# A change to a kernel

A Trainium2 kernel in raw Bass. Each change is traced through the code before it is run; then its result is given, and at the end why.

## The inputs

From the reference program:

~~~python
kernel_name = 'mk_xattn_ffn_d1_seqx_r4_b34ea5'
~~~

The reference program's inputs, by name, type and shape:

~~~text
x: float32 [8, 256, 256]
ctx_1024: float32 [8, 77, 256]
L0_xattn_ln_gamma: float32 [256]
L0_xattn_ln_beta: float32 [256]
L0_xattn_w_q: float32 [256, 1024]
L0_xattn_w_kv: float32 [256, 2048]
L0_xattn_w_out: float32 [1024, 256]
L0_xattn_b_out: float32 [256]
L0_xattn_gate: float32 [1]
L0_ffn_w_gate: int32 [768, 256]
L0_ffn_w_up: int32 [768, 256]
L0_ffn_w_down: int32 [256, 768]
~~~

## The kernel

This version passes the check below. Parts that the changes do not touch are left out, as marked.

~~~python
from contextlib import ExitStack
import concourse.bass as bass
from concourse import mybir
F32 = mybir.dt.float32
F32R = mybir.dt.float32r
I32 = mybir.dt.int32
ACT = mybir.ActivationFunctionType
ALU = mybir.AluOpType
AXIS_X = mybir.AxisListType.X
P = 128
BANK = 512
HEADS = 16
EPS = 1e-5
RSQRT_SEED = 0x5F3759DF
HOISTED = 2
PE_ORDER = "T0 S2 T1 X1T S3 V0 XT G0 G1 T2 G2 S0 T3 G3 G4 V1 G5 S1 O0 O1 D0 D1".split()
DVE_ORDER = "LN1 M2 LN Z2 X1 M3 O0 H0 Z3 H1 H2 M0 H3 H4 O1 H5 M1 Z0 Z1 R0 R1 AG Y0 Y1".split()
ACT_ORDER = "Ta C0 C1 X1 E2 O0 X t0 E3 Tb t1 h0 t2 C2 h1 C3 t3 h2 E0 t4 O1 h3 t5 h4 h5 E1".split()
POOL_ORDER = "P2 Ta X P3 h0 B h1 h2 h3 Tb h4 h5 P0 P1".split()
SP_ORDER = "LN RES V OUT".split()
PE_START = "v0 v2 v1 XT v3 v4 v5 FL S0 v6 S1 v7 v8 v9".split()
ACT_START = "Ta X v3 v2 v1 v5 v4 Tb v6 E0 E1 WO".split()
DVE_START = "F0 LN v0 F2 B0 F1 B2 B1 BC BR M0 M1 Z0 v7 v8 v9 Z1".split()
POOL_START = "XS Ta X Tb P0 P1 WO".split()
ACT_TS = "1 3 4 6 7".split()
WARM_UP = (8, 12, 18, 6)
STATS_PER_JOB = 2
EXACT = 4096.0
QUANT = 1.0 / 127.0
def xattn_ffn_kernel(nc, x, ctx_in, ln_gamma, ln_beta, w_q, w_kv, w_out, b_out, gate,
                     w_gate, w_up, w_down, out):
    B, S, D = x.shape
    K = ctx_in.shape[1]
    INNER = w_q.shape[1]
    DH = INNER // HEADS
    HID = w_gate.shape[0]
    DC = D // P
    NT = S // P
    IC = INNER // P
    FC = HID // P
    HK = HEADS * K
    HG = HEADS // 2
    HB = HG // 2
    CR = B * K
    RC = (CR + P - 1) // P
    HALF = B // 2
    HC = HALF * K
    SCALE = DH ** -0.5
    NU = 2 * NT
    GK = HG * K
    BK = HB * K
    Q = NT * P
    WP = 4
    VS = 4
    LN_STEPS = 2 + 9
    X_STEPS = 4 + 12
# ... lines 57 to 60 left out
    v_scratch = nc.dram_tensor("v_scratch", (CR, INNER), F32, kind="Internal").ap()
    whole, weights_in, parts_in, before_loop = ExitStack(), ExitStack(), ExitStack(), ExitStack()
    with whole:
        def sem(name):
            return whole.enter_context(nc.semaphore(name))
        def sb(name, shape, dt=F32, where=whole):
            return where.enter_context(nc.sbuf_tensor(name, shape, dt))
# ... lines 68 to 74 left out
        tgate = sb("tgate", [P, 1])
# ... lines 76 to 115 left out
        xn = sb("xn", [P, DC, Q])
        xn_hi = sb("xn_hi", [P, DC, Q], F32R)
        xn_lo = sb("xn_lo", [P, DC, Q], F32R)
        probs = sb("probs", [P, NU, GK])
        top = sb("top", [P, NU, HG])
# ... lines 121 to 134 left out
        x2_hi = sb("x2_hi", [P, DC, Q], F32R)
        x2_lo = sb("x2_lo", [P, DC, Q], F32R)
# ... lines 137 to 146 left out
        tmp = sb("tmp", [P, NT])
        spare = sb("spare", [P, 1])
        ps = whole.enter_context(nc.psum_tensor("ps", [P, 8, BANK], F32))
        ps_s = ps[:, 0:4, :].rearrange("p (u r) n -> p u r n", u=2)
        ps_p = ps[:, 4:6, :]
        ps_m = ps[:, 6:8, :]
        s_in = {n: sem(f"in_{n}") for n in "ctx wq wv wo wg wu wd small".split()}
        s_wk = [sem(f"in_wk_{i}") for i in range(WP)]
        s_xs = [sem(f"x_for_stats_{i}") for i in range(2)]
# ... lines 156 to 170 left out
        scores_done, pt_done, pv_done = sem("scores_done"), sem("pt_done"), sem("pv_done")
        xt_done, x2t_done, gu_done = sem("xt_done"), sem("x2t_done"), sem("gu_done")
        down_done, proj_done = sem("down_done"), sem("proj_done")
        max_done, sub_done, sum_done, rec_done = sem("max_done"), sem("sub_done"), sem("sum_done"), sem("rec_done")
        olo_done, x2lo_done, gated, hid_done = sem("olo_done"), sem("x2lo_done"), sem("gated"), sem("hid_done")
# ... lines 176 to 178 left out
        xhat_done, y_done = sem("xhat_done"), sem("y_done")
        exp_done, pt_copied, ohi_done = sem("exp_done"), sem("pt_copied"), sem("ohi_done")
        thi_done, tanh_done, hhi_done = sem("thi_done"), sem("tanh_done"), sem("hhi_done")
        x2hi_done, xn_done, xnhi_done = sem("x2hi_done"), sem("xn_done"), sem("xnhi_done")
        probs_done, tlo_done, hlo_done = sem("probs_done"), sem("tlo_done"), sem("hlo_done")
        xres_biased, xnlo_done = sem("xres_biased"), sem("xnlo_done")
        shared = [n for n in PE_ORDER if n in ("X1T", "XT", "G0", "G1", "G2", "G3", "G4", "G5", "D0", "D1", "O0", "O1")]
        bank = {n: i % 2 for i, n in enumerate(shared)}
        def last_user(b, name):
            at = shared.index(name) - 2
            while at >= 0:
                n, k = shared[at], int(shared[at][1]) if shared[at][1].isdigit() else 0
                if n == "XT" and not (isinstance(b, int) and b >= B - 1):
                    return xn_done, DC * (b + 2)
                if n[0] == "O" and not (isinstance(b, int) and b == B):
                    return x1_done, NT * b + k + 1
                if isinstance(b, int) and b == 0 and n in stand_in:
                    return s_dve, by_dve[stand_in[n]]
                if not (isinstance(b, int) and b == 0):
                    if n == "X1T":
                        return x2lo_done, b
                    if n[0] == "G":
                        return hid_done, FC * (b - 1) + k + 1
                    if n[0] == "D":
                        return y_done, NT * (b - 1) + k + 1
                at -= 2
            return None
        def wait(eng, s, value):
            if isinstance(value, int) and value <= 0:
                return
            eng.wait_ge(s, value)
# ... lines 210 to 218 left out
        stand_in = {n: first_f + i for i, n in enumerate(m for m in PE_ORDER if m == "X1T" or m[0] in "GD")}
        copied_at = {"X1" if n == "X1T" else ("H" if n[0] == "G" else "Y") + n[1]: m for n, m in stand_in.items()}
        jobs += [(w, f) for w in ("wg", "wu", "wd") for f in range(FC // 2)]
        other = 6 + 1 - bank["XT"]
        def banks_of(n):
            j = jobs[n]
            if j[0] == "ctx":
                return [j[1]]
            if j[0] == "k":
                at = 2 * ((j[1] + 1) % 3)
                return [at, at + 1]
            if j[0] == "wq":
                return [6 + j[1] % 2]
            if j[0] == "t":
                at = 2 * ((n - first_t) % 4)
                return [at, at + 1]
            if j[0] == "v":
                return [(4, 5, other)[(n - first_v) % 3]]
            return [6 + bank[{m: n for n, m in stand_in.items()}[n]]]
        def job_of(token):
            if token[0] == "v":
                return first_v + int(token[1:])
        act_t = {first_t + i for i in range(4 * IC) if str(i % 8) in ACT_TS}
        both = [n for n in range(first_t)]
# ... lines 243 to 248 left out
        holder, before = {}, []
# ... lines 250 to 252 left out
        def evacuated(eng, n):
            if n in by_act:
                eng.wait_ge(s_act, by_act[n])
            if n in by_dve:
                eng.wait_ge(s_dve, by_dve[n])
        turn_parity = [0]
        def residual_of(b, ago=0):
            return stream[:, (turn_parity[0] + ago) % 2]
        def last(b):
            return isinstance(b, int) and b == B
        def gate_up_psum(b, f):
            return ps[:, f, :] if last(b) else ps_m[:, bank[f"G{f}"], :]
        def rows(r):
            return min(P, CR - r * P)
        def psum_of(n):
            j, b = jobs[n], banks_of(n)[0]
            if j[0] == "ctx":
                return ps[:, b, 0:DC * P].rearrange("p (c r) -> p c r", c=DC)[:, :, 0:rows(j[1])]
            if j[0] == "v":
                return ps[0:rows(j[1]), b, :]
            if j[0] == "k":
                return ps[:, b:b + 2, 0:HC]
            if j[0] == "t":
                return ps[:, b:b + 2, 0:HC].rearrange("p e (b k) -> p e b k", k=K)
            return ps[:, b, :].rearrange("p (c r) -> p c r", c=2)
        def target(n):
            j = jobs[n]
            if j[0] == "v":
                return v_out[0:rows(j[1]), j[1] % VS, j[2] * BANK:(j[2] + 1) * BANK]
            if j[0] == "wg":
                return wg_t[:, :, j[1] * 2 * P:(j[1] + 1) * 2 * P]
            if j[0] == "wu":
                return wu_t[:, :, j[1] * 2 * P:(j[1] + 1) * 2 * P]
            if j[0] == "wd":
                return wd_t[:, 2 * j[1]:2 * j[1] + 2, :]
            return t_all[:, j[3], j[2] * HALF:(j[2] + 1) * HALF,
                         2 * j[1] * K:2 * (j[1] + 1) * K].rearrange("p b (e k) -> p e b k", e=2)
        def parts(n):
            j = jobs[n]
            if j[0] == "ctx":
                cols = slice(j[1] * P, j[1] * P + rows(j[1]))
                return [(psum_of(n), ct_hi[:, :, cols], ct_lo[:, :, cols])]
            if j[0] == "k":
                return [(psum_of(n), kt_hi[:, j[1], :].rearrange("p (n c) -> p n c", n=2),
                         kt_lo[:, j[1], :].rearrange("p (n c) -> p n c", n=2))]
            pairs = slice(2 * j[1], 2 * j[1] + 2)
            return [(psum_of(n), wqt_hi[:, pairs, :], wqt_lo[:, pairs, :])]
        def rsqrt(step, r, v, half, tmp):
            tt = nc.gpsimd.tensor_tensor
            n = v.shape[1]
            step(tt(half, v, consts[:, 1, 0:n], ALU.mult))
            step(nc.gpsimd.tensor_scalar(r.bitcast(I32), v.bitcast(I32), -0.5, RSQRT_SEED, ALU.mult, ALU.add))
            for _ in range(3):
                step(tt(tmp, r, r, ALU.mult))
                step(tt(tmp, tmp, half, ALU.mult))
                step(tt(tmp, tmp, consts[:, 2, 0:n], ALU.add))
                step(tt(r, tmp, r, ALU.mult))
        def start(order, stages):
            for name in order:
                part, fn, *args = stages.get(name, (None, None))
                if part == "start":
                    fn(*args)
                elif part == "next":
                    fn(0, *args)
                else:
                    stages["job"](job_of(name))
        def batches(eng, order, stages):
            def body(b, now=True, ffn=True, nxt=True, parity=1):
                turn_parity[0] = b % 2 if isinstance(b, int) else parity
                for name in order:
                    part, fn, *args = stages[name]
                    if part == "now" and now:
                        fn(b, *args)
                    if part == "ffn" and ffn:
                        fn(b, *args)
                    if part == "ffn" and not ffn and "fill" in stages:
                        stages["fill"](name)
                    if part == "next" and nxt:
                        fn(b + 1, *args)
            body(0, ffn=False)
            for b in range(1, B - 1):
                body(b)
            body(B - 1, nxt=False)
            body(B, now=False, nxt=False)
        block = whole.enter_context(nc.Block())
        @block.sync
        def _(sp):
            def weights_in_place(i):
                for f in range(FC // 2):
                    evacuated(sp, first_f + i * FC // 2 + f)
                sp.dma_start((wg, wu, wd)[i][:].bitcast(F32), (wg_t, wu_t, wd_t)[i][:]).then_inc(s_wf[i], 16)
            def load_res(b):
                if isinstance(b, int) and b == 0:
                    sp.wait_ge(s_job, last_v + 1)
                if isinstance(b, int) and b == 1:
                    sp.wait_ge(s_wf[0], 16)
                if not (isinstance(b, int) and b < 2):
                    sp.wait_ge(y_out, 16 * (b - 1))
                sp.dma_start(residual_of(b), x_dram[:, b]).then_inc(xres_in, 16)
            def load_ln(n):
                wait(sp, xhat_done, NT * n)
                sp.dma_start(x_ln[:], x_dram[:, n]).then_inc(xln_in, 16)
            def store(b):
                sp.wait_ge(y_done, NT * b)
                sp.dma_start(out_dram[:, b - 1], residual_of(b, 1)).then_inc(y_out, 16)
            def load_v(n):
                if isinstance(n, int) and n == 1:
                    weights_in_place(0)
                    weights_in_place(1)
                    sp.wait_ge(s_vrest, 16 * (RC - 1))
                wait(sp, pv_done, NU * n)
                sp.dma_start(v[:], v_scratch.rearrange("(b k) n -> b k n", k=K)[n]).then_inc(v_in, 16)
                if isinstance(n, int) and n == 1:
                    weights_in_place(2)
            sp.dma_start(ctx_raw[:, 0:RC - 1, :],
                         ctx_rows[0:(RC - 1) * P, :].rearrange("(r p) d -> p r d", p=P)).then_inc(s_in["ctx"], 16)
            sp.dma_start(ctx_raw[0:rows(RC - 1), RC - 1, :], ctx_rows[(RC - 1) * P:CR, :]).then_inc(s_in["ctx"], 16)
            w_kv_rows = w_kv.rearrange("(c p) n -> p c n", p=P)
            for i in range(WP):
                cols = slice(i * INNER // WP, (i + 1) * INNER // WP)
                sp.dma_start(wk_raw[:, :, cols], w_kv_rows[:, :, cols]).then_inc(s_wk[i], 16)
                if i == 0:
                    sp.dma_start(wq_raw[:], w_q.rearrange("(c p) n -> p c n", p=P)).then_inc(s_in["wq"], 16)
            sp.dma_start(wv_raw[:], w_kv_rows[:, :, INNER:2 * INNER]).then_inc(s_in["wv"], 16)
            for name, raw, w in (("wg", wg_raw, w_gate), ("wu", wu_raw, w_up), ("wd", wd_raw, w_down)):
                sp.dma_start(raw[:].bitcast(I32), w.rearrange("(r p) n -> p r n", p=P)).then_inc(s_in[name], 16)
            for b in range(B - 1, -1, -1):
                if b < B - 2:
                    sp.wait_ge(s_stat, NT * (B - 2 - b))
                sp.dma_start((x_hat if b % 2 else x_ln)[:], x_dram[:, b]).then_inc(xln_in if b == 0 else s_xs[b % 2], 16)
            sp.wait_ge(s_job, last_t + 1)
            sp.dma_start(wo_raw[:], w_out.rearrange("(i p) n -> p i n", p=P)).then_inc(s_in["wo"], 16)
            for r in range(RC):
                for n in range(2):
                    evacuated(sp, first_v + 2 * r + n)
                sp.dma_start(v_scratch[r * P:r * P + rows(r), :],
                             v_out[0:rows(r), r % VS, :]).then_inc(s_vfirst if r == 0 else s_vrest, 16)
                if r == 1:
                    sp.wait_ge(s_vfirst, 16)
                    load_v(0)
            batches(sp, SP_ORDER, {"RES": ("now", load_res), "LN": ("next", load_ln),
                                   "OUT": ("ffn", store), "V": ("next", load_v)})
            sp.wait_ge(y_out, 16 * B)
        @block.tensor
        def _(pe):
# ... lines 398 to 471 left out
            def warm_up(at, times):
                for _ in range(times):
                    mm(ps[:, at, 0:P], ident[:], ident[:], start=True, stop=True)
            def transpose_largest():
                pe.wait_ge(s_row, 1)
                evacuated(pe, last_t - 2)
                nc.tensor.transpose(ps[0:1, 3, 0:P], largest_row[:], ident[:]).then_inc(s_rows, 1)
# ... lines 479 to 485 left out
            def claim(b, name):
                if isinstance(b, int) and b < 0:
                    return
                user = last_user(b, name)
                if user:
                    pe.wait_ge(*user)
            def scores(b, u):
# ... lines 493 to 495 left out
                    pe.wait_ge(xnlo_done, b + 1)
                if t == 0:
                    pe.wait_ge(tlo_done, 2 * b + g + 1)
                wait(pe, sub_done, NU * b + u - 1)
                if isinstance(b, int) and b == 0 and u == 1:
                    pe.wait_ge(s_flag, 1)
                qs = slice(t * P, (t + 1) * P)
                for r in range(2):
                    o = ps_s[:, u % 2, r, 0:BK]
                    cols = slice((g * HG + r * HB) * K, (g * HG + (r + 1) * HB) * K)
                    for c in range(DC):
                        mm(o, xn_hi[:, c, qs], t_hi[:, c, cols], start=c == 0, stop=False)
                        mm(o, xn_hi[:, c, qs], t_lo[:, c, cols], start=False, stop=False)
                        ins = mm(o, xn_lo[:, c, qs], t_hi[:, c, cols], start=False, stop=c == DC - 1)
                ins.then_inc(scores_done, 1)
            def transpose_probs(b, g, t):
                u = NT * g + t
                pe.wait_ge(probs_done, NU * b + u + 1)
                if isinstance(b, int) and b == 0 and u == 0:
                    for n in range(last_v - 2, last_v + 1):
                        evacuated(pe, n)
                for q in range(2):
                    m = 2 * t + q
                    if m < 2:
                        wait(pe, olo_done, NU * b + 2 * g + m - 1)
                    else:
                        pe.wait_ge(pt_copied, 8 * b + 4 * g + m - 1)
                    for h in range(HB):
                        hh = q * HB + h
                        ins = nc.tensor.transpose(ps_p[0:K, m % 2, h * P:(h + 1) * P],
                                                  probs[:, u, hh * K:(hh + 1) * K], ident[:])
                    ins.then_inc(pt_done, 1)
            def values(b, g):
                pe.wait_ge(pt_copied, 8 * b + 4 * g + 4)
                if g == 0:
                    pe.wait_ge(v_in, 16 * (b + 1))
                for i in range(2):
                    for pair in range(2):
                        for e in range(2):
                            h = 4 * i + 2 * pair + e
                            gh = g * HG + h
                            ins = mm(ps_p[e * DH:(e + 1) * DH, i, pair * Q:(pair + 1) * Q],
                                     v[:, gh * DH:(gh + 1) * DH], pt[:, h, :], start=True, stop=True)
                    ins.then_inc(pv_done, 1)
            def transpose_x(n):
                pe.wait_ge(xhat_done, NT * (n + 1))
                if isinstance(n, int) and n == 0:
                    evacuated(pe, last_t)
                claim(n - 1, "XT")
                for c in range(DC):
                    for t in range(NT):
                        ins = nc.tensor.transpose(ps_m[:, bank["XT"], c * Q + t * P:c * Q + (t + 1) * P],
                                                  x_hat[:, t, c * P:(c + 1) * P], ident[:])
                ins.then_inc(xt_done, 1)
            def transpose_x1(b):
                if last(b):
                    warm_up(0, WARM_UP[2])
                pe.wait_ge(x1hat_done, NT * b)
                for c in range(DC):
                    for t in range(NT):
                        ins = nc.tensor.transpose(ps_m[:, bank["X1T"], c * Q + t * P:c * Q + (t + 1) * P],
                                                  x1_hat[:, t, c * P:(c + 1) * P], ident[:])
                ins.then_inc(x2t_done, 1)
                if last(b):
                    warm_up(0, WARM_UP[3])
            def whole(ap, general):
                return ap.bitcast(F32) if general else ap
            def gate_up(b, f, general):
                if f == 0:
                    pe.wait_ge(s_wf[0], 16)
                    pe.wait_ge(s_wf[1], 16)
                    pe.wait_ge(x2hi_done, b)
                    pe.wait_ge(x2lo_done, b)
                if not last(b):
# ... lines 570 to 577 left out
            def last_down(general):
                for f in range(FC):
                    pe.wait_ge(hlo_done, FC * (B - 1) + f + 1)
                    for t in range(NT):
                        o = ps_m[:, bank[f"D{t}"], 0:D]
                        ts = slice(t * P, (t + 1) * P)
                        mm(o, whole(h_hi[:, f, ts], general), whole(wd[:, f, :], general), start=f == 0, stop=False)
                        ins = mm(o, whole(h_lo[:, f, ts], general), whole(wd[:, f, :], general), start=False, stop=f == FC - 1)
                        if f == FC - 1:
                            ins.then_inc(down_done, 1)
            def down(b, t, general):
# ... lines 589 to 594 left out
                    pe.wait_ge(hhi_done, FC * b)
                    pe.wait_ge(hlo_done, FC * b)
                claim(b, f"D{t}")
                o = ps_m[:, bank[f"D{t}"], 0:D]
                ts = slice(t * P, (t + 1) * P)
                for f in range(FC):
                    mm(o, whole(h_hi[:, f, ts], general), whole(wd[:, f, :], general), start=f == 0, stop=False)
                    ins = mm(o, whole(h_lo[:, f, ts], general), whole(wd[:, f, :], general), start=False, stop=f == FC - 1)
                ins.then_inc(down_done, 1)
            def project(b, t):
                if isinstance(b, int) and b == 0 and t == 0:
                    pe.wait_ge(s_wol, 1)
                if t == 0:
                    pe.wait_ge(ohi_done, NU * (b + 1))
                    pe.wait_ge(olo_done, NU * (b + 1))
                claim(b, f"O{t}")
                o = ps_m[:, bank[f"O{t}"], 0:D]
                ts = slice(t * P, (t + 1) * P)
                for i in range(IC):
                    mm(o, o_hi[:, i, ts], wo_hi[:, i, :], start=i == 0, stop=False)
# ... lines 615 to 639 left out
        def _(act):
# ... lines 641 to 646 left out
            def copy(n):
                act.wait_ge(s_job, n + 1)
                if n < first_t:
                    for part in parts(n):
                        ins = nc.scalar.copy(part[1], part[0])
                    ins.then_inc(s_act, 1)
                else:
                    if jobs[n][0] == "v" and jobs[n][1] == VS:
                        act.wait_ge(s_vfirst, 16)
                    nc.scalar.copy(target(n), psum_of(n)).then_inc(s_act, 1)
            def wk_part(i):
                cols = slice(i * INNER // WP, (i + 1) * INNER // WP)
                act.wait_ge(s_wk[i], 16)
                nc.scalar.copy(wk_hi[:, :, cols], wk_raw[:, :, cols]).then_inc(s_wkh, 1)
            def wout_hi():
                act.wait_ge(s_in["wo"], 16)
                act.wait_ge(s_job, last_v + 1)
                nc.scalar.copy(wo_hi[:], wo_raw[:]).then_inc(s_woh, 1)
            for n in act_jobs:
                if n < first_v:
# ... lines 667 to 672 left out
                if n == first_t - 1:
                    act.wait_ge(s_in["small"], 64)
                    nc.scalar.activation(tgate[:], tgate[:], ACT.Tanh).then_inc(s_tgate, 1)
            def exponentials(b, u):
                act.wait_ge(sub_done, NU * b + u + 1)
                nc.scalar.activation(probs[:, u, :], probs[:, u, :], ACT.Exp, scale=SCALE).then_inc(exp_done, 1)
            def copy_pt(b, g, t):
                for q in range(2):
                    m = 4 * g + 2 * t + q
                    act.wait_ge(pt_done, 8 * b + m + 1)
                    if t == 0 and q == 0:
                        wait(act, pv_done, NU * b + 2 * g)
                        if isinstance(b, int) and b == 0 and g == 0:
                            act.wait_ge(s_vrest, 16 * (RC - 1))
                    nc.scalar.copy(pt[:, q * HB:(q + 1) * HB, t * P:(t + 1) * P],
                                   ps_p[0:K, m % 2, :].rearrange("k (h q) -> k h q", h=HB)).then_inc(pt_copied, 1)
            def copy_o(b, g):
                for i in range(2):
                    n = 2 * g + i
                    act.wait_ge(pv_done, NU * b + n + 1)
                    if n == 0:
                        wait(act, proj_done, NT * b)
                    nc.scalar.copy(o_hi[:, 2 * n:2 * n + 2, :],
                                   ps_p[:, i, :].rearrange("p (i q) -> p i q", i=2)).then_inc(ohi_done, 1)
            def split_t(n, g):
                if isinstance(n, int) and n == 0:
                    act.wait_ge(s_job, last_t + 1)
                    act.wait_ge(s_dve, max(by_dve[m] for m in by_dve if m <= last_t))
                    act.wait_ge(s_act, max(by_act[m] for m in by_act if m <= last_t))
                if not (isinstance(n, int) and n == 0):
                    act.wait_ge(scores_done, NU * (n - 1) + NT * (g + 1))
                    act.wait_ge(tlo_done, 2 * (n - 1) + g + 1)
                nc.scalar.copy(t_hi[:, :, g * GK:(g + 1) * GK],
                               t_all[:, :, n, g * GK:(g + 1) * GK]).then_inc(thi_done, 1)
            def affine_x(n):
                act.wait_ge(xt_done, n + 1)
                if not (isinstance(n, int) and n == 0):
                    act.wait_ge(xnhi_done, n)
                    act.wait_ge(xnlo_done, n)
                for c in range(DC):
                    nc.scalar.activation(xn[:, c, :], ps_m[:, bank["XT"], c * Q:(c + 1) * Q], ACT.Identity,
                                         scale=gamma[:, c:c + 1], bias=beta[:, c:c + 1]).then_inc(xn_done, 1)
                act.wait_ge(xn_done, DC * (n + 1))
                if not (isinstance(n, int) and n == 0):
                    act.wait_ge(scores_done, NU * n)
                nc.scalar.copy(xn_hi[:], xn[:]).then_inc(xnhi_done, 1)
            def split_x2(b):
                act.wait_ge(x2t_done, b)
                nc.scalar.copy(x2_hi[:], ps_m[:, bank["X1T"], :].rearrange("p (c q) -> p c q", c=DC)).then_inc(x2hi_done, 1)
            def tanh(b, f):
                act.wait_ge(gu_done, FC * (b - 1) + f + 1)
                if f >= 2:
                    act.wait_ge(gated, FC * (b - 1) + f - 1)
                nc.scalar.activation(tanh_g[:, f % 2, :], gate_up_psum(b, f)[:, 0:Q], ACT.Tanh,
                                     scale=QUANT / 2).then_inc(tanh_done, 1)
            def split_h(b, f):
                act.wait_ge(hid_done, FC * (b - 1) + f + 1)
                nc.scalar.copy(h_hi[:, f, :], hid[:, f % 2, :]).then_inc(hhi_done, 1)
            stages = {"X1": ("ffn", split_x2), "X": ("next", affine_x),
                      "Ta": ("next", split_t, 0), "Tb": ("next", split_t, 1)}
# ... lines 733 to 761 left out
            def step(ins):
                steps[0] += 1
                ins.then_inc(s_ln, 1)
                if steps[0] < X_STEPS:
                    pool.wait_ge(s_ln, steps[0])
            def x_scales():
                pool.wait_ge(consts_set, 3)
                pool.wait_ge(s_aggr, B * NT)
                tt = nc.gpsimd.tensor_tensor
                step(nc.gpsimd.tensor_copy(mean1[:], mv1[:, :, 0]))
                step(nc.gpsimd.tensor_scalar(var1[:], mv1[:, :, 1], 1.0 + EPS, EPS * EPS, ALU.mult, ALU.add))
                rsqrt(step, rstd1[:], var1[:], half1[:], tmp1[:])
                assert steps[0] == X_STEPS
            def wout_lo():
                pool.wait_ge(s_woh, 1)
                nc.gpsimd.tensor_tensor(wo_lo[:], wo_raw[:], wo_hi[:].bitcast(F32), ALU.subtract).then_inc(s_wol, 1)
            def normalise(b, u):
                pool.wait_ge(rec_done, NU * b + u + 1)
                p = probs[:, u, :].rearrange("p (h k) -> p h k", k=K)
                nc.gpsimd.tensor_tensor(p, p, total[:, u, :].unsqueeze(2).to_broadcast([P, HG, K]),
                                        ALU.mult).then_inc(probs_done, 1)
            def split_t(n, g):
                pool.wait_ge(thi_done, 2 * n + g + 1)
                cols = slice(g * GK, (g + 1) * GK)
                nc.gpsimd.tensor_tensor(t_lo[:, :, cols], t_all[:, :, n, cols], t_hi[:, :, cols].bitcast(F32),
                                        ALU.subtract).then_inc(tlo_done, 1)
            def split_xn(n):
                pool.wait_ge(xnhi_done, n + 1)
                nc.gpsimd.tensor_tensor(xn_lo[:], xn[:], xn_hi[:].bitcast(F32), ALU.subtract).then_inc(xnlo_done, 1)
            def split_h(b, f):
                pool.wait_ge(hhi_done, FC * (b - 1) + f + 1)
                nc.gpsimd.tensor_tensor(h_lo[:, f, :], hid[:, f % 2, :], h_hi[:, f, :].bitcast(F32),
                                        ALU.subtract).then_inc(hlo_done, 1)
            def bias_x(b):
                if isinstance(b, int) and b == 0:
                    pool.wait_ge(s_bias, 1)
                pool.wait_ge(xres_in, 16 * (b + 1))
                nc.gpsimd.tensor_tensor(residual_of(b), residual_of(b), bias[:].unsqueeze(1).to_broadcast([P, NT, D]),
                                        ALU.add).then_inc(xres_biased, 1)
# ... lines 801 to 810 left out
        def _(dve):
            def copy(n):
                dve.wait_ge(s_job, n + 1)
                if n < first_t:
                    dve.wait_ge(s_act, by_act[n])
                    for psum, hi, lo in parts(n):
                        ins = nc.vector.tensor_tensor(lo, psum, hi.bitcast(F32), ALU.subtract)
                    ins.then_inc(s_dve, 1)
                else:
                    if jobs[n][0] == "v" and jobs[n][1] == VS:
                        dve.wait_ge(s_vfirst, 16)
                    nc.vector.tensor_copy(target(n), psum_of(n)).then_inc(s_dve, 1)
            def stat(i):
                b, t = B - 1 - i // NT, i % NT
                if b == 0:
                    dve.wait_ge(xln_in, 16)
                else:
                    dve.wait_ge(s_xs[b % 2], 16 * ((B - b - 1) // 2 + 1))
                if i >= 2:
                    dve.wait_ge(s_aggr, i - 1)
                nc.vector.bn_stats(stats1[:, i % 2, :], (x_hat if b % 2 else x_ln)[:, t, :]).then_inc(s_stat, 1)
                dve.wait_ge(s_stat, i + 1)
                nc.vector.bn_aggr(mv1[:, NT * b + t, :], stats1[:, i % 2, :]).then_inc(s_aggr, 1)
            def to_float(i):
                name, raw = (("wg", wg_raw), ("wu", wu_raw), ("wd", wd_raw))[i]
                dve.wait_ge(s_in[name], 16)
                nc.vector.tensor_copy(raw[:], raw[:].bitcast(I32)).then_inc(s_float[i], 1)
            def largest_weight(i):
                dve.wait_ge(s_float[i], 1)
                raw = (wg_raw, wu_raw, wd_raw)[i]
                nc.vector.tensor_reduce(largest[:, i:i + 1], raw[:].rearrange("p a b -> p (a b)"), AXIS_X, ALU.max,
                                        apply_absolute_value=True).then_inc(s_large[i], 1)
            def largest_of_partition():
                for s in s_large:
                    dve.wait_ge(s, 1)
                nc.vector.reduce_max(largest_row[:], largest[:], AXIS_X).then_inc(s_row, 1)
            def exactness():
                dve.wait_ge(s_rows, 1)
                nc.vector.reduce_max(largest_of_all[:], ps[0:1, 3, 0:P], AXIS_X).then_inc(s_flag, 1)
                dve.wait_ge(s_flag, 1)
                nc.vector.tensor_scalar(inexact[:], largest_of_all[:], EXACT, None, ALU.is_gt).then_inc(s_flag, 1)
            stats_at = 0
            for n in dve_jobs:
# ... lines 854 to 860 left out
                if n == first_t - 1:
                    dve.wait_ge(s_tgate, 1)
                    nc.vector.tensor_scalar(bias[:], bias[:], tgate[:, 0:1], None, ALU.mult).then_inc(s_bias, 1)
            def maxima(b, u):
                dve.wait_ge(scores_done, NU * b + u + 1)
                s = ps_s[:, u % 2, :, 0:BK].rearrange("p r (h k) -> p r h k", k=K)
                if not (isinstance(b, int) and b == 0):
                    dve.wait_ge(sub_done, NU * (b - 1) + u + 1)
                nc.vector.reduce_max(top[:, u, :].rearrange("p (r h) -> p r h", r=2), s, AXIS_X).then_inc(max_done, 1)
                dve.wait_ge(max_done, NU * b + u + 1)
                if not (isinstance(b, int) and b == 0):
                    dve.wait_ge(pt_done, 8 * (b - 1) + 2 * (u + 1))
                nc.vector.tensor_tensor(
                    probs[:, u, :].rearrange("p (r h k) -> p r h k", r=2, k=K), s,
                    top[:, u, :].rearrange("p (r h) -> p r h", r=2).unsqueeze(3).to_broadcast([P, 2, HB, K]),
                    ALU.subtract).then_inc(sub_done, 1)
            def sums(b, u):
                dve.wait_ge(exp_done, NU * b + u + 1)
                if not (isinstance(b, int) and b == 0):
                    dve.wait_ge(probs_done, NU * (b - 1) + u + 1)
                nc.vector.reduce_sum(total[:, u, :], probs[:, u, :].rearrange("p (h k) -> p h k", k=K),
                                     AXIS_X).then_inc(sum_done, 1)
                dve.wait_ge(sum_done, NU * b + u + 1)
                nc.vector.reciprocal(total[:, u, :], total[:, u, :]).then_inc(rec_done, 1)
            def split_o(b, g):
                for i in range(2):
                    n = 2 * g + i
                    dve.wait_ge(ohi_done, NU * b + n + 1)
                    if n == 0:
                        wait(dve, proj_done, NT * b)
                        if isinstance(b, int) and b == 0:
                            dve.wait_ge(s_wol, 1)
                    nc.vector.tensor_tensor(o_lo[:, 2 * n:2 * n + 2, :],
                                            ps_p[:, i, :].rearrange("p (i q) -> p i q", i=2),
                                            o_hi[:, 2 * n:2 * n + 2, :].bitcast(F32), ALU.subtract).then_inc(olo_done, 1)
            def split_x2(b):
                dve.wait_ge(x2hi_done, b)
                nc.vector.tensor_tensor(x2_lo[:], ps_m[:, bank["X1T"], :].rearrange("p (c q) -> p c q", c=DC),
                                        x2_hi[:].bitcast(F32), ALU.subtract).then_inc(x2lo_done, 1)
            def hidden(b, f):
                n = FC * (b - 1) + f
                dve.wait_ge(tanh_done, n + 1)
                if f >= 2:
                    dve.wait_ge(hlo_done, n - 1)
                nc.vector.scalar_tensor_tensor(hid[:, f % 2, :], tanh_g[:, f % 2, :], 1.0,
                                               gate_up_psum(b, f)[:, 0:Q], ALU.add, ALU.mult).then_inc(gated, 1)
                dve.wait_ge(gated, n + 1)
                nc.vector.tensor_tensor(hid[:, f % 2, :], hid[:, f % 2, :], gate_up_psum(b, f)[:, Q:2 * Q],
                                        ALU.mult).then_inc(hid_done, 1)
            def normalise_x(n):
                if isinstance(n, int) and n == 0:
                    dve.wait_ge(s_ln, X_STEPS)
                dve.wait_ge(xln_in, 16 * (n + 1))
                if not (isinstance(n, int) and n == 0):
                    dve.wait_ge(xt_done, n)
                for t in range(NT):
                    col = NT * n + t
                    at = slice(col, col + 1) if isinstance(n, int) else bass.ds(col, 1)
                    nc.vector.tensor_scalar(x_hat[:, t, :], x_ln[:, t, :], mean1[:, at], rstd1[:, at],
                                            ALU.subtract, ALU.mult).then_inc(xhat_done, 1)
            def result(b, t):
                dve.wait_ge(down_done, NT * (b - 1) + t + 1)
                x1 = residual_of(b, 1)[:, t, :]
                nc.vector.scalar_tensor_tensor(x1, ps_m[:, bank[f"D{t}"], 0:D], 0.5 * QUANT ** 3, x1, ALU.mult, ALU.add).then_inc(y_done, 1)
            def residual(b, t):
                dve.wait_ge(proj_done, NT * b + t + 1)
                if t == 0:
                    dve.wait_ge(xres_biased, b + 1)
                x1 = residual_of(b)[:, t, :]
                nc.vector.scalar_tensor_tensor(x1, ps_m[:, bank[f"O{t}"], 0:D], tgate[:, 0:1], x1,
                                               ALU.mult, ALU.add).then_inc(x1_done, 1)
                dve.wait_ge(x1_done, NT * b + t + 1)
                nc.vector.bn_stats(stats[:, t, :], x1).then_inc(stat_done, 1)
            def aggregate(b):
                dve.wait_ge(stat_done, NT * (b + 1))
                nc.vector.memset(spare[:], 0.0).then_inc(spare_cleared, 1)
                for t in range(NT):
                    nc.vector.bn_aggr(mv[:, t, :], stats[:, t, :]).then_inc(aggr_done, 1)
                norm_scale(b)
# ... lines 940 to 942 left out
                def step(ins):
                    done[0] += 1
                    ins.then_inc(ln_step, 1)
                    if done[0] < LN_STEPS * (b + 1):
                        dve.wait_ge(ln_step, done[0])
# ... lines 948 to 955 left out
            def normalise_x1(b):
                dve.wait_ge(ln_step, LN_STEPS * (b + 1))
                for t in range(NT):
                    nc.vector.tensor_scalar(x1_hat[:, t, :], residual_of(b, 1)[:, t, :], mv[:, t, 0:1], rstd[:, t:t + 1],
                                            ALU.subtract, ALU.mult).then_inc(x1hat_done, 1)
# ... lines 961 to 980 left out
_INS = ["x", "ctx_1024", "L0_xattn_ln_gamma", "L0_xattn_ln_beta", "L0_xattn_w_q", "L0_xattn_w_kv",
        "L0_xattn_w_out", "L0_xattn_b_out", "L0_xattn_gate", "L0_ffn_w_gate", "L0_ffn_w_up", "L0_ffn_w_down"]
def kernel(**inputs):
# ... lines 984 to 988 left out
    for name in _INS:
        a = np.ascontiguousarray(inputs[name])
        arrays[f"in_{name}"] = a
        args.append(nc.dram_tensor(f"in_{name}", a.shape, mybir.dt.from_np(a.dtype), kind="ExternalInput").ap())
    shape = arrays["in_x"].shape
    args.append(nc.dram_tensor("out", shape, F32, kind="ExternalOutput").ap())
# ... lines 995 to 998 left out
~~~

## The check

Each version is built for the chip and then run in the instruction-level simulator with its race detector on. The run must end, and the outputs must be finite and agree with the reference within bounds. A version can fail by a data race, a semaphore race, a deadlock, NaN or inf, wrong values, a read of memory that it has not written, or a refusal by the build. The simulator fills memory that was never written with NaN and refuses most reads of bytes that still belong to an earlier tile. The race detector takes semaphore waits and drains, with what follows from them, as order. Queue order serves between TensorE's matmuls and transposes, except in the row-tile case below; on another engine it does not order a compute instruction's write after an earlier compute instruction's read, whatever the distance. It also counts as data races, when nothing orders them, two engines on one PSUM bank and 32-partition quadrant, reads included; two matmuls from different row tiles of one tiling mode into one bank and quadrant; and two Pool instructions in which different Q7 cores both read or both write the same 16 partitions, the cores being counted from each operand's start partition. A wait on an engine's compute instruction covers its earlier compute instructions. Most reads of SBUF or PSUM bytes last written under another tensor's name are refused, padding included.

## Change 1, to the kernel above

~~~diff
--- before.py
+++ after.py
@@ -13,11 +13,13 @@
 EPS = 1e-5
 RSQRT_SEED = 0x5F3759DF
 HOISTED = 2
-PE_ORDER = "T0 S2 T1 X1T S3 V0 XT G0 G1 T2 G2 S0 T3 G3 G4 V1 G5 S1 O0 O1 D0 D1".split()
-DVE_ORDER = "LN1 M2 LN Z2 X1 M3 O0 H0 Z3 H1 H2 M0 H3 H4 O1 H5 M1 Z0 Z1 R0 R1 AG Y0 Y1".split()
-ACT_ORDER = "Ta C0 C1 X1 E2 O0 X t0 E3 Tb t1 h0 t2 C2 h1 C3 t3 h2 E0 t4 O1 h3 t5 h4 h5 E1".split()
-POOL_ORDER = "P2 Ta X P3 h0 B h1 h2 h3 Tb h4 h5 P0 P1".split()
-SP_ORDER = "LN RES V OUT".split()
+MISC_BANKS = (6, 7, 3)
+SCORE_BANKS = (0, 1, 2)
+PE_ORDER = "T0 S2 T1 X1T S3 V0 XT G0 G1 G2 T2 G3 S0 T3 G4 G5 V1 S1 O0 O1 D0 D1".split()
+DVE_ORDER = "LN1 M2 LN Z2 X1 M3 O0 H0 Z3 H1 H2 M0 H3 H4 O1 Z0 H5 M1 R0 Z1 R1 AG Y0 Y1".split()
+ACT_ORDER = "Ta C0 C1 E2 X1 O0 X t0 t1 E3 t2 h0 C2 Tb t3 h1 C3 h2 t4 E0 h3 O1 h4 t5 h5 E1".split()
+POOL_ORDER = "P2 Ta X h0 P3 B h1 h2 h3 h4 Tb P0 h5 P1".split()
+SP_ORDER = "RES V LN OUT".split()
 PE_START = "v0 v2 v1 XT v3 v4 v5 FL S0 v6 S1 v7 v8 v9".split()
 ACT_START = "Ta X v3 v2 v1 v5 v4 Tb v6 E0 E1 WO".split()
 DVE_START = "F0 LN v0 F2 B0 F1 B2 B1 BC BR M0 M1 Z0 v7 v8 v9 Z1".split()
@@ -147,9 +149,7 @@
         tmp = sb("tmp", [P, NT])
         spare = sb("spare", [P, 1])
         ps = whole.enter_context(nc.psum_tensor("ps", [P, 8, BANK], F32))
-        ps_s = ps[:, 0:4, :].rearrange("p (u r) n -> p u r n", u=2)
         ps_p = ps[:, 4:6, :]
-        ps_m = ps[:, 6:8, :]
         s_in = {n: sem(f"in_{n}") for n in "ctx wq wv wo wg wu wd small".split()}
         s_wk = [sem(f"in_wk_{i}") for i in range(WP)]
         s_xs = [sem(f"x_for_stats_{i}") for i in range(2)]
@@ -183,9 +183,9 @@
         probs_done, tlo_done, hlo_done = sem("probs_done"), sem("tlo_done"), sem("hlo_done")
         xres_biased, xnlo_done = sem("xres_biased"), sem("xnlo_done")
         shared = [n for n in PE_ORDER if n in ("X1T", "XT", "G0", "G1", "G2", "G3", "G4", "G5", "D0", "D1", "O0", "O1")]
-        bank = {n: i % 2 for i, n in enumerate(shared)}
+        bank = {n: MISC_BANKS[i % len(MISC_BANKS)] for i, n in enumerate(shared)}
         def last_user(b, name):
-            at = shared.index(name) - 2
+            at = shared.index(name) - len(MISC_BANKS)
             while at >= 0:
                 n, k = shared[at], int(shared[at][1]) if shared[at][1].isdigit() else 0
                 if n == "XT" and not (isinstance(b, int) and b >= B - 1):
@@ -201,7 +201,7 @@
                         return hid_done, FC * (b - 1) + k + 1
                     if n[0] == "D":
                         return y_done, NT * (b - 1) + k + 1
-                at -= 2
+                at -= len(MISC_BANKS)
             return None
         def wait(eng, s, value):
             if isinstance(value, int) and value <= 0:
@@ -219,7 +219,7 @@
         stand_in = {n: first_f + i for i, n in enumerate(m for m in PE_ORDER if m == "X1T" or m[0] in "GD")}
         copied_at = {"X1" if n == "X1T" else ("H" if n[0] == "G" else "Y") + n[1]: m for n, m in stand_in.items()}
         jobs += [(w, f) for w in ("wg", "wu", "wd") for f in range(FC // 2)]
-        other = 6 + 1 - bank["XT"]
+        other = MISC_BANKS[0]
         def banks_of(n):
             j = jobs[n]
             if j[0] == "ctx":
@@ -234,7 +234,7 @@
                 return [at, at + 1]
             if j[0] == "v":
                 return [(4, 5, other)[(n - first_v) % 3]]
-            return [6 + bank[{m: n for n, m in stand_in.items()}[n]]]
+            return [bank[{m: n for n, m in stand_in.items()}[n]]]
         def job_of(token):
             if token[0] == "v":
                 return first_v + int(token[1:])
@@ -258,10 +258,12 @@
         turn_parity = [0]
         def residual_of(b, ago=0):
             return stream[:, (turn_parity[0] + ago) % 2]
+        def score_bank(b, u, r):
+            return SCORE_BANKS[(2 * NU * b + 2 * u + r) % len(SCORE_BANKS)]
         def last(b):
             return isinstance(b, int) and b == B
         def gate_up_psum(b, f):
-            return ps[:, f, :] if last(b) else ps_m[:, bank[f"G{f}"], :]
+            return ps[:, f, :] if last(b) else ps[:, bank[f"G{f}"], :]
         def rows(r):
             return min(P, CR - r * P)
         def psum_of(n):
@@ -350,7 +352,9 @@
                     sp.wait_ge(y_out, 16 * (b - 1))
                 sp.dma_start(residual_of(b), x_dram[:, b]).then_inc(xres_in, 16)
             def load_ln(n):
-                wait(sp, xhat_done, NT * n)
+                if n >= B:
+                    return
+                sp.wait_ge(xhat_done, NT * n)
                 sp.dma_start(x_ln[:], x_dram[:, n]).then_inc(xln_in, 16)
             def store(b):
                 sp.wait_ge(y_done, NT * b)
@@ -390,7 +394,8 @@
                 if r == 1:
                     sp.wait_ge(s_vfirst, 16)
                     load_v(0)
-            batches(sp, SP_ORDER, {"RES": ("now", load_res), "LN": ("next", load_ln),
+            load_ln(1)
+            batches(sp, SP_ORDER, {"RES": ("now", load_res), "LN": ("next", lambda n: load_ln(n + 1)),
                                    "OUT": ("ffn", store), "V": ("next", load_v)})
             sp.wait_ge(y_out, 16 * B)
         @block.tensor
@@ -496,18 +501,18 @@
                     pe.wait_ge(xnlo_done, b + 1)
                 if t == 0:
                     pe.wait_ge(tlo_done, 2 * b + g + 1)
-                wait(pe, sub_done, NU * b + u - 1)
                 if isinstance(b, int) and b == 0 and u == 1:
                     pe.wait_ge(s_flag, 1)
                 qs = slice(t * P, (t + 1) * P)
                 for r in range(2):
-                    o = ps_s[:, u % 2, r, 0:BK]
+                    o = ps[:, score_bank(b, u, r), 0:BK]
+                    wait(pe, sub_done, 2 * NU * b + 2 * u + r + 1 - len(SCORE_BANKS))
                     cols = slice((g * HG + r * HB) * K, (g * HG + (r + 1) * HB) * K)
                     for c in range(DC):
                         mm(o, xn_hi[:, c, qs], t_hi[:, c, cols], start=c == 0, stop=False)
                         mm(o, xn_hi[:, c, qs], t_lo[:, c, cols], start=False, stop=False)
                         ins = mm(o, xn_lo[:, c, qs], t_hi[:, c, cols], start=False, stop=c == DC - 1)
-                ins.then_inc(scores_done, 1)
+                    ins.then_inc(scores_done, 1)
             def transpose_probs(b, g, t):
                 u = NT * g + t
                 pe.wait_ge(probs_done, NU * b + u + 1)
@@ -544,7 +549,7 @@
                 claim(n - 1, "XT")
                 for c in range(DC):
                     for t in range(NT):
-                        ins = nc.tensor.transpose(ps_m[:, bank["XT"], c * Q + t * P:c * Q + (t + 1) * P],
+                        ins = nc.tensor.transpose(ps[:, bank["XT"], c * Q + t * P:c * Q + (t + 1) * P],
                                                   x_hat[:, t, c * P:(c + 1) * P], ident[:])
                 ins.then_inc(xt_done, 1)
             def transpose_x1(b):
@@ -553,7 +558,7 @@
                 pe.wait_ge(x1hat_done, NT * b)
                 for c in range(DC):
                     for t in range(NT):
-                        ins = nc.tensor.transpose(ps_m[:, bank["X1T"], c * Q + t * P:c * Q + (t + 1) * P],
+                        ins = nc.tensor.transpose(ps[:, bank["X1T"], c * Q + t * P:c * Q + (t + 1) * P],
                                                   x1_hat[:, t, c * P:(c + 1) * P], ident[:])
                 ins.then_inc(x2t_done, 1)
                 if last(b):
@@ -579,7 +584,7 @@
                 for f in range(FC):
                     pe.wait_ge(hlo_done, FC * (B - 1) + f + 1)
                     for t in range(NT):
-                        o = ps_m[:, bank[f"D{t}"], 0:D]
+                        o = ps[:, bank[f"D{t}"], 0:D]
                         ts = slice(t * P, (t + 1) * P)
                         mm(o, whole(h_hi[:, f, ts], general), whole(wd[:, f, :], general), start=f == 0, stop=False)
                         ins = mm(o, whole(h_lo[:, f, ts], general), whole(wd[:, f, :], general), start=False, stop=f == FC - 1)
@@ -595,7 +600,7 @@
                     pe.wait_ge(hhi_done, FC * b)
                     pe.wait_ge(hlo_done, FC * b)
                 claim(b, f"D{t}")
-                o = ps_m[:, bank[f"D{t}"], 0:D]
+                o = ps[:, bank[f"D{t}"], 0:D]
                 ts = slice(t * P, (t + 1) * P)
                 for f in range(FC):
                     mm(o, whole(h_hi[:, f, ts], general), whole(wd[:, f, :], general), start=f == 0, stop=False)
@@ -608,7 +613,7 @@
                     pe.wait_ge(ohi_done, NU * (b + 1))
                     pe.wait_ge(olo_done, NU * (b + 1))
                 claim(b, f"O{t}")
-                o = ps_m[:, bank[f"O{t}"], 0:D]
+                o = ps[:, bank[f"O{t}"], 0:D]
                 ts = slice(t * P, (t + 1) * P)
                 for i in range(IC):
                     mm(o, o_hi[:, i, ts], wo_hi[:, i, :], start=i == 0, stop=False)
@@ -674,7 +679,7 @@
                     act.wait_ge(s_in["small"], 64)
                     nc.scalar.activation(tgate[:], tgate[:], ACT.Tanh).then_inc(s_tgate, 1)
             def exponentials(b, u):
-                act.wait_ge(sub_done, NU * b + u + 1)
+                act.wait_ge(sub_done, 2 * (NU * b + u + 1))
                 nc.scalar.activation(probs[:, u, :], probs[:, u, :], ACT.Exp, scale=SCALE).then_inc(exp_done, 1)
             def copy_pt(b, g, t):
                 for q in range(2):
@@ -700,7 +705,7 @@
                     act.wait_ge(s_dve, max(by_dve[m] for m in by_dve if m <= last_t))
                     act.wait_ge(s_act, max(by_act[m] for m in by_act if m <= last_t))
                 if not (isinstance(n, int) and n == 0):
-                    act.wait_ge(scores_done, NU * (n - 1) + NT * (g + 1))
+                    act.wait_ge(scores_done, 2 * (NU * (n - 1) + NT * (g + 1)))
                     act.wait_ge(tlo_done, 2 * (n - 1) + g + 1)
                 nc.scalar.copy(t_hi[:, :, g * GK:(g + 1) * GK],
                                t_all[:, :, n, g * GK:(g + 1) * GK]).then_inc(thi_done, 1)
@@ -710,15 +715,15 @@
                     act.wait_ge(xnhi_done, n)
                     act.wait_ge(xnlo_done, n)
                 for c in range(DC):
-                    nc.scalar.activation(xn[:, c, :], ps_m[:, bank["XT"], c * Q:(c + 1) * Q], ACT.Identity,
+                    nc.scalar.activation(xn[:, c, :], ps[:, bank["XT"], c * Q:(c + 1) * Q], ACT.Identity,
                                          scale=gamma[:, c:c + 1], bias=beta[:, c:c + 1]).then_inc(xn_done, 1)
                 act.wait_ge(xn_done, DC * (n + 1))
                 if not (isinstance(n, int) and n == 0):
-                    act.wait_ge(scores_done, NU * n)
+                    act.wait_ge(scores_done, 2 * NU * n)
                 nc.scalar.copy(xn_hi[:], xn[:]).then_inc(xnhi_done, 1)
             def split_x2(b):
                 act.wait_ge(x2t_done, b)
-                nc.scalar.copy(x2_hi[:], ps_m[:, bank["X1T"], :].rearrange("p (c q) -> p c q", c=DC)).then_inc(x2hi_done, 1)
+                nc.scalar.copy(x2_hi[:], ps[:, bank["X1T"], :].rearrange("p (c q) -> p c q", c=DC)).then_inc(x2hi_done, 1)
             def tanh(b, f):
                 act.wait_ge(gu_done, FC * (b - 1) + f + 1)
                 if f >= 2:
@@ -862,18 +867,22 @@
                     dve.wait_ge(s_tgate, 1)
                     nc.vector.tensor_scalar(bias[:], bias[:], tgate[:, 0:1], None, ALU.mult).then_inc(s_bias, 1)
             def maxima(b, u):
-                dve.wait_ge(scores_done, NU * b + u + 1)
-                s = ps_s[:, u % 2, :, 0:BK].rearrange("p r (h k) -> p r h k", k=K)
-                if not (isinstance(b, int) and b == 0):
-                    dve.wait_ge(sub_done, NU * (b - 1) + u + 1)
-                nc.vector.reduce_max(top[:, u, :].rearrange("p (r h) -> p r h", r=2), s, AXIS_X).then_inc(max_done, 1)
-                dve.wait_ge(max_done, NU * b + u + 1)
-                if not (isinstance(b, int) and b == 0):
+                half = 2 * (NU * b + u)
+                psum = [ps[:, score_bank(b, u, r), 0:BK].rearrange("p (h k) -> p h k", k=K) for r in range(2)]
+                heads = [slice(r * HB, (r + 1) * HB) for r in range(2)]
+                for r in range(2):
+                    dve.wait_ge(scores_done, half + r + 1)
+                    if b > 0:
+                        dve.wait_ge(sub_done, half + r + 1 - 2 * NU)
+                    nc.vector.reduce_max(top[:, u, heads[r]], psum[r], AXIS_X).then_inc(max_done, 1)
+                if b > 0:
                     dve.wait_ge(pt_done, 8 * (b - 1) + 2 * (u + 1))
-                nc.vector.tensor_tensor(
-                    probs[:, u, :].rearrange("p (r h k) -> p r h k", r=2, k=K), s,
-                    top[:, u, :].rearrange("p (r h) -> p r h", r=2).unsqueeze(3).to_broadcast([P, 2, HB, K]),
-                    ALU.subtract).then_inc(sub_done, 1)
+                for r in range(2):
+                    dve.wait_ge(max_done, half + r + 1)
+                    nc.vector.tensor_tensor(
+                        probs[:, u, r * BK:(r + 1) * BK].rearrange("p (h k) -> p h k", k=K), psum[r],
+                        top[:, u, heads[r]].unsqueeze(2).to_broadcast([P, HB, K]),
+                        ALU.subtract).then_inc(sub_done, 1)
             def sums(b, u):
                 dve.wait_ge(exp_done, NU * b + u + 1)
                 if not (isinstance(b, int) and b == 0):
@@ -895,7 +904,7 @@
                                             o_hi[:, 2 * n:2 * n + 2, :].bitcast(F32), ALU.subtract).then_inc(olo_done, 1)
             def split_x2(b):
                 dve.wait_ge(x2hi_done, b)
-                nc.vector.tensor_tensor(x2_lo[:], ps_m[:, bank["X1T"], :].rearrange("p (c q) -> p c q", c=DC),
+                nc.vector.tensor_tensor(x2_lo[:], ps[:, bank["X1T"], :].rearrange("p (c q) -> p c q", c=DC),
                                         x2_hi[:].bitcast(F32), ALU.subtract).then_inc(x2lo_done, 1)
             def hidden(b, f):
                 n = FC * (b - 1) + f
@@ -921,13 +930,13 @@
             def result(b, t):
                 dve.wait_ge(down_done, NT * (b - 1) + t + 1)
                 x1 = residual_of(b, 1)[:, t, :]
-                nc.vector.scalar_tensor_tensor(x1, ps_m[:, bank[f"D{t}"], 0:D], 0.5 * QUANT ** 3, x1, ALU.mult, ALU.add).then_inc(y_done, 1)
+                nc.vector.scalar_tensor_tensor(x1, ps[:, bank[f"D{t}"], 0:D], 0.5 * QUANT ** 3, x1, ALU.mult, ALU.add).then_inc(y_done, 1)
             def residual(b, t):
                 dve.wait_ge(proj_done, NT * b + t + 1)
                 if t == 0:
                     dve.wait_ge(xres_biased, b + 1)
                 x1 = residual_of(b)[:, t, :]
-                nc.vector.scalar_tensor_tensor(x1, ps_m[:, bank[f"O{t}"], 0:D], tgate[:, 0:1], x1,
+                nc.vector.scalar_tensor_tensor(x1, ps[:, bank[f"O{t}"], 0:D], tgate[:, 0:1], x1,
                                                ALU.mult, ALU.add).then_inc(x1_done, 1)
                 dve.wait_ge(x1_done, NT * b + t + 1)
                 nc.vector.bn_stats(stats[:, t, :], x1).then_inc(stat_done, 1)
~~~

### Trace

1. The hunks in order.
 - Constants: `MISC_BANKS = (6, 7, 3)`, `SCORE_BANKS = (0, 1, 2)`; all five orders move.
 - The views `ps_s` and `ps_m` go; users index `ps` with a bank number.
 - `bank`, `last_user`: stride 3 instead of 2. `other` becomes 6. `banks_of` returns `bank[...]`.
 - `score_bank` is new; `gate_up_psum` uses `ps[:, bank]`, but keeps `ps[:, f, :]` for the last batch.
 - `load_ln` runs one batch further ahead: `load_ln(1)` first, then `n + 1` in the loop, with a return at `n >= B`.
 - `scores`: one bank per half, a `sub_done` wait per half, `scores_done` once per half.
 - Bank renames for XT, X1T, D, O on PE, ACT and DVE.
 - `exponentials`, `split_t`, `affine_x`: thresholds doubled.
 - `maxima`: split into two halves; `max_done` and `sub_done` step twice per unit.

2. Bank map. `shared` under the new order is X1T, XT, G0, G1, G2, G3, G4, G5, O0, O1, D0, D1. Banks: X1T 6, XT 7, G0 3, G1 6, G2 7, G3 3, G4 6, G5 7, O0 3, O1 6, D0 7, D1 3. `other` was 6+1-1 = 6 and remains 6, away from XT.

3. Do score halves reuse a bank too early? Half index h = 2·NU·b+2u+r sits in bank h%3, and its wait is `sub_done` >= h-2. Half h-3 is the (h-2)th subtraction, so its readers are complete. First trips: h=0,1,2 carry no wait (value <= 0); h=3 in bank 0 waits for 1; h=4 for 2. NU=4 gives h=8 for batch 1, bank 2, waiting for 6, which is half 5 in bank 2. The count is exact.

4. Can the halves deadlock at the start? `S1` needs h=3, hence `M0`'s first subtraction. `M0` needs only scores_done 1 and 2, from `S0`. DVE runs `M0 M1` in that order. `max_done` reaches half+r+1 with two increments per unit, so the subtraction waits match. `exponentials` waits for 2·(NU·b+u+1), both halves. `split_t` at 2·(NU·(n-1)+NT·(g+1)) and `affine_x` at 2·NU·n match the doubled count.

5. Bank 3 at startup: `transpose_largest` writes `ps[0:1, 3, 0:P]` and DVE reads it in `exactness`. Does the first new user of bank 3, stand-in G0 in body 0, come after that read? On PE, `S1` in `PE_START` waits `s_flag >= 1`, incremented by that reduction, and G0 is later on the same engine. The T-job use of banks 2 and 3 was closed by `evacuated(pe, last_t - 2)`. The stand-in's own wait is in `job`, left out.

6. Bank reuse across batches. X1T (index 0) has no claim; bank 6 was last O1 of batch b-1, read under `x1_done`. `x1hat_done` NT·b follows that on DVE. XT has none either; bank 7 was D0, read in DVE's Y0 of the previous body, before LN on DVE, and `xhat_done` covers earlier DVE work. G0 follows D1 in bank 3: `x2lo_done` b comes from DVE's X1, after the previous Y1. XT(1) follows XT(0): `xnlo_done` 1, awaited by `S0`, covers affine_x(0). These hold.

7. Inside a body: G1 claims X1T (`x2lo_done`), G2 claims XT (`xn_done`, DC·(b+2)), G3 claims G0, G4 claims G1, G5 claims G2, O0 claims G3, O1 claims G4, D0 claims G5, D1 claims O0 (`x1_done`, NT·b+1). Every predecessor in a bank is named in the middle batches.

8. Middle-trip cycles. G5 needs H2 on DVE, which needs `hlo_done` of f=0. ACT's h0 follows t2, whose G2 precedes T2 on PE; Pool's h0 precedes P3, so T3 does not hold it. DVE's M0 follows H2 and needs S0, before T3. H4 needs G4, after T3, which needs P3 from Z3, earlier on DVE. No cycle appears.

9. SP: `load_ln(1)` waits xhat_done NT, from normalise_x(0), whose input is loaded earlier. In body b, `load_ln(b+2)` waits NT·(b+2), produced by LN(b+1) in body b, whose load was one body earlier. At n = B the function returns, so no out-of-range load occurs. `xln_in` keeps counting one per batch.

10. Last trip, body B. `gate_up_psum` gives `ps[:, f, :]` for f = 0..5, so f=3 occupies bank 3. `last_down` writes `o = ps[:, bank[f"D{t}"], 0:D]`: D0 in bank 7, D1 in bank 3. Formerly the two D banks were 6 and 7, disjoint from 0..5. Is the bank-3 write held until f=3 has been consumed?

11. `last_down` at its f=0 waits `hlo_done, FC * (B - 1) + 1`, then issues both t=0 and t=1 with `start=f == 0`. That covers only Pool's h0, hence H0 and earlier DVE work. H3 on DVE waits `hlo_done` >= n-1 = FC·(B-1)+2 for f=3, i.e. Pool's h1, so H3 can only start after the increment that already frees PE. H3 reads `gate_up_psum(b, 3)` twice, columns 0:Q and Q:2Q of bank 3. ACT's t3 reads it too and waits `gated` of f=1, unrelated to PE.

12. Could another line close it? The printed `claim(b, f"D{t}")` is in the body of `down`, while `last_down` holds no claim; some lines of `down` and `gate_up` are left out, including how `last_down` is reached. A wait for hid_done f=3 there would close it, and the printed per-f waits of `last_down`, which overlap it with H1..H5, show no such wait. PE queue order puts the writes after the gate/up matmuls, but not after DVE's reads.

13. Effect: PE writes bank 3 in all quadrants while DVE's H3 and perhaps ACT's t3 have yet to read it, with no ordering. The Trainium skill's PSUM page states that two engines on one bank and quadrant collide, reads against writes included. The start matmul also overwrites the gate columns, so values would be damaged as well, but the unordered access is met first.

14. Ranking: the bank-3 conflict between `last_down`'s D1 matmuls and `hidden(B, 3)` is present on every schedule, since H3 must follow the same Pool chain that releases PE. Score ring, startup flag and LN prefetch close. The forecast is a data race in PSUM bank 3 in the last batch.

Verdict before the run: it fails with a data race (chance of passing: 5 in 100).

### Result

The version failed with a data race.

~~~text
PsumBankConflict: PSUM bank conflict (core 0): PE WRITE(ps) and the earlier Activation READ(ps) both use PSUM bank 3, partitions 0-31, and nothing orders them: the earlier instruction is Activation instruction #318 and engine PE is only synchronized with Activation instructions through #317.
Prior Instruction I-5881 : ACT Activation wait:S[gated]>=44 out=[dt.float32@tanh_g_set+256:[[512, 128], [1, 256]]] in=[dt.float32@ps_set+1536:[[4096, 128], [1, 256]], 0, 0.003937007874015748, 0] func=ActivationFunctionType.Tanh  update:S[tanh_done]++1
Current Instruction I-5135 :  PE Matmult out=[dt.float32@ps_set+1536:[[4096, 128], [1, 256]]] in=[dt.float32r@wd_set:[[1536, 128], [1, 256]], dt.float32r@h_hi_set+128:[[1536, 128], [1, 128]]] start_tensor_calc=True stop_tensor_calc=False tile_size=(128, 128) tile_position=(0, 0) 
~~~

## Trying a fix

Steps 10 and 11 found this. The PE write at `ps_set+1536` is D1's first matmul in bank 3; `gated` >= 44 marks the earlier Activation read as t3's, #318, beyond PE's #317. Gate/up f=3 must leave D1's bank; bank 6 is free after `split_x2`.

~~~diff
--- before.py
+++ after.py
@@ -264,5 +264,6 @@
             return isinstance(b, int) and b == B
         def gate_up_psum(b, f):
-            return ps[:, f, :] if last(b) else ps[:, bank[f"G{f}"], :]
+            at = bank["X1T"] if f == bank["D1"] else f
+            return ps[:, at if last(b) else bank[f"G{f}"], :]
         def rows(r):
             return min(P, CR - r * P)
~~~

In the last batch f=3 moves to bank 6, so the gate/up banks are 0, 1, 2, 6, 4, 5 and the D banks 7, 3. Both X1T readers finish before `gate_up` passes `x2hi_done` and `x2lo_done`. The left-out matmul lines likely use `gate_up_psum`, since `ps_m` is gone. No count changes. The main risks are a left-out warm-up in bank 6 and a later fault that the stop hid. Chance of passing: 88 in 100.

The patched version passed the check.

The pass confirms that moving chunk 3 to bank 6 removes the conflict in the simulator; the patched version was not run on a chip. The patch cures the fault: D1's bank no longer holds a last-batch chunk. No wait is added, and the score ring and orders stay. The try's "must leave" is too strict: a wait in `last_down` for `hid_done` of chunk 3 before D1's first matmul would also order the accesses, since H3 follows `tanh_done` of t3 (not run). The forecast guessed that the left-out matmul lines use `gate_up_psum`; the pass agrees with that. No other printed place needs the same mend.

## Why change 1 failed

The deciding rule, from the check and the Trainium skill's PSUM page, is that two engines may not use one bank and quadrant without order, reads included. Before the change D0 and D1 had banks 6 and 7, outside the chunks' 0 to 5.

A chip is exposed to harm (not run): simultaneous access raises `PSUM_COLLISION`, and D1 may overwrite chunk 3's gate columns before H3 reads them.

The trace in hindsight. The forecast of the trace was right. Steps 10 to 12 decided it.

Step 11 is false in "covers only Pool's h0, hence H0 and earlier DVE work": `split_h` on Pool waits `hhi_done`, so ACT's h0 and the t0, t1 and t2 before it are covered too. The reported read is the next ACT item of the last batch.

Step 14 names `hidden(B, 3)`; the message names ACT's read first, while the H3 pair stays unreported. Step 12 leaned partly on left-out lines, and the message settles that no hidden wait covers t3. The pass of the patched version, with the same orders, score ring and `load_ln` lines, settles steps 3, 4, 8 and 9 for the simulator.

To carry over. When a ring of PSUM banks gains a bank or moves one, list every special-case path that indexes banks directly, such as a last-batch layout, and check that each use of a shared bank is ordered, directly or through other waits, after the earlier uses of the same quadrants by other engines.
